# Building of the one-hot destination matrices for aggregation, split between VectorE and ScalarE

A Trainium2 kernel in raw Bass, reviewed for correctness before it was run.

## The reference

~~~python
import numpy as np
import jax
import jax.numpy as jnp
def _softmax(x, axis=-1):
    return jax.nn.softmax(x, axis=axis)
def _gelu(x):
    return jax.nn.gelu(x, approximate=True)
def _silu(x):
    return jax.nn.silu(x)
def _sigmoid(x):
    return jax.nn.sigmoid(x)
def _layernorm(x, axis=-1, eps=1e-05):
    m = jnp.mean(x, axis=axis, keepdims=True)
    v = jnp.var(x, axis=axis, keepdims=True)
    return (x - m) / jnp.sqrt(v + eps)
def _scatter_add(tgt, idx, src, axis=0):
    return tgt.at[idx].add(src)
def _segment_sum(src, seg, n):
    return jax.ops.segment_sum(src, seg, n)
kernel_name = 'mk_gnn_preln_d1_gnn_r8_884bc8'
def setup_inputs(seed: int=0):
    np.random.seed(seed)
    _w = jnp.asarray
    def _rec_inputs():
        import jax
        import jax.numpy as jnp
        _gk = jax.random.key(seed)
        x = -0.000202 + 1 * jax.random.normal(jax.random.fold_in(_gk, 1), (12500, 128), jnp.float32)
        src = jax.random.randint(jax.random.fold_in(_gk, 2), (400000,), 0, 12500, jnp.int32)
        dst = jnp.minimum((12500 * jax.random.uniform(jax.random.fold_in(_gk, 3), (400000,)) ** 2.0).astype(jnp.int32), 99999)
        _o = jnp.argsort(dst, stable=True)
        src = src[_o]
        dst = dst[_o]
        edge_attr_32 = 0.000196303 + 1.00016 * jax.random.normal(jax.random.fold_in(_gk, 13), (400000, 32), jnp.float32)
        edge_weight1 = jax.random.uniform(jax.random.fold_in(_gk, 14), (400000, 1), jnp.float32, 0.0, 1)
        node_vec1 = jax.random.uniform(jax.random.fold_in(_gk, 15), (12500, 1), jnp.float32, 0.0, 1)
        return (x, src, dst, edge_attr_32, edge_weight1, node_vec1)
    x, src, dst, edge_attr_32, edge_weight1, node_vec1 = _rec_inputs()
    def _L0_gnn_setup():
        import jax, jax.numpy as jnp
        import numpy as np
        N, E = (6250, 100000)
        C, A_ALL, RAD_IN, FC1, FC2 = (128, 256, 32, 64, 64)
        H, AH, VH = (8, 16, 16)
        def _radial_mlp(x, w1, b1, w2, b2, w3, b3):
            x = jax.nn.silu(x @ w1 + b1)
            x = jax.nn.silu(x @ w2 + b2)
            return x @ w3 + b3
        def _smooth_leaky_relu(x, a=0.2):
            return 0.5 * (1.0 + a) * x + 0.5 * (1.0 - a) * x * (2.0 * jax.nn.sigmoid(x) - 1.0)
        def _segment_softmax(scores, seg, num_segments):
            m = jax.ops.segment_max(scores, seg, num_segments=num_segments)
            m = jnp.where(jnp.isfinite(m), m, 0.0)
            e = jnp.exp(scores - m[seg])
            s = jax.ops.segment_sum(e, seg, num_segments=num_segments)
            return e / (s[seg] + 1e-16)
        key = jax.random.key(seed)
        ks = jax.random.split(key, 16)
        def g(k, shape):
            scale = 1.0 / np.sqrt(shape[0])
            return jax.random.normal(k, shape, dtype=jnp.float32) * scale
        return {'node_input': jax.random.normal(ks[0], (N, C), dtype=jnp.float32), 'node_attr': jnp.ones((N, 1), jnp.float32), 'edge_attr': jax.random.uniform(ks[1], (E, 1), dtype=jnp.float32), 'edge_scalars': jax.random.normal(ks[2], (E, RAD_IN), dtype=jnp.float32), 'edge_src': jax.random.randint(ks[3], (E,), 0, N, dtype=jnp.int32), 'edge_dst': jax.random.randint(ks[4], (E,), 0, N, dtype=jnp.int32), 'batch': jnp.zeros((N,), jnp.int32), 'w_src': g(ks[5], (C, C)), 'b_src': jnp.zeros((C,), jnp.float32), 'w_dst': g(ks[6], (C, C)), 'fc_w1': g(ks[7], (RAD_IN, FC1)), 'fc_b1': jnp.zeros((FC1,), jnp.float32), 'fc_w2': g(ks[8], (FC1, FC2)), 'fc_b2': jnp.zeros((FC2,), jnp.float32), 'fc_w3': g(ks[9], (FC2, C)), 'fc_b3': jnp.zeros((C,), jnp.float32), 'w_sep': g(ks[10], (C, A_ALL)), 'b_sep': jnp.zeros((A_ALL,), jnp.float32), 'alpha_dot': jax.random.normal(ks[11], (1, H, AH), dtype=jnp.float32) * np.sqrt(2.0 / (H * AH)), 'w_proj': g(ks[12], (H * VH, C)), 'b_proj': jnp.zeros((C,), jnp.float32)}
    _L0_gnn_all = _L0_gnn_setup()
    _L0_gnn_in = {k: v for k, v in _L0_gnn_all.items() if k in ('w_src', 'b_src', 'w_dst', 'fc_w1', 'fc_b1', 'fc_w2', 'fc_b2', 'fc_w3', 'fc_b3', 'w_sep', 'b_sep', 'alpha_dot', 'w_proj', 'b_proj')}
    del _L0_gnn_all
    return {'x': x, 'src': src, 'dst': dst, 'edge_attr_32': edge_attr_32, 'edge_weight1': edge_weight1, 'node_vec1': node_vec1, 'L0_gnn_w_src': _L0_gnn_in['w_src'], 'L0_gnn_b_src': _L0_gnn_in['b_src'], 'L0_gnn_w_dst': _L0_gnn_in['w_dst'], 'L0_gnn_fc_w1': _L0_gnn_in['fc_w1'], 'L0_gnn_fc_b1': _L0_gnn_in['fc_b1'], 'L0_gnn_fc_w2': _L0_gnn_in['fc_w2'], 'L0_gnn_fc_b2': _L0_gnn_in['fc_b2'], 'L0_gnn_fc_w3': _L0_gnn_in['fc_w3'], 'L0_gnn_fc_b3': _L0_gnn_in['fc_b3'], 'L0_gnn_w_sep': _L0_gnn_in['w_sep'], 'L0_gnn_b_sep': _L0_gnn_in['b_sep'], 'L0_gnn_alpha_dot': _L0_gnn_in['alpha_dot'], 'L0_gnn_w_proj': _L0_gnn_in['w_proj'], 'L0_gnn_b_proj': _L0_gnn_in['b_proj']}
def reference(x, src, dst, edge_attr_32, edge_weight1, node_vec1, L0_gnn_w_src, L0_gnn_b_src, L0_gnn_w_dst, L0_gnn_fc_w1, L0_gnn_fc_b1, L0_gnn_fc_w2, L0_gnn_fc_b2, L0_gnn_fc_w3, L0_gnn_fc_b3, L0_gnn_w_sep, L0_gnn_b_sep, L0_gnn_alpha_dot, L0_gnn_w_proj, L0_gnn_b_proj):
    import jax
    import jax.numpy as jnp
    def _L0_gnn_ref(node_input, node_attr, edge_attr, edge_scalars, edge_src, edge_dst, batch, w_src, b_src, w_dst, fc_w1, fc_b1, fc_w2, fc_b2, fc_w3, fc_b3, w_sep, b_sep, alpha_dot, w_proj, b_proj):
        import jax, jax.numpy as jnp
        import numpy as np
        N, E = (6250, 100000)
        C, A_ALL, RAD_IN, FC1, FC2 = (128, 256, 32, 64, 64)
        H, AH, VH = (8, 16, 16)
        def _radial_mlp(x, w1, b1, w2, b2, w3, b3):
            x = jax.nn.silu(x @ w1 + b1)
            x = jax.nn.silu(x @ w2 + b2)
            return x @ w3 + b3
        def _smooth_leaky_relu(x, a=0.2):
            return 0.5 * (1.0 + a) * x + 0.5 * (1.0 - a) * x * (2.0 * jax.nn.sigmoid(x) - 1.0)
        def _segment_softmax(scores, seg, num_segments):
            m = jax.ops.segment_max(scores, seg, num_segments=num_segments)
            m = jnp.where(jnp.isfinite(m), m, 0.0)
            e = jnp.exp(scores - m[seg])
            s = jax.ops.segment_sum(e, seg, num_segments=num_segments)
            return e / (s[seg] + 1e-16)
        n_nodes = node_input.shape[0]
        n_edges = edge_src.shape[0]
        msg_src = node_input @ w_src + b_src
        msg_dst = node_input @ w_dst
        message = msg_src[edge_src] + msg_dst[edge_dst]
        rad_w = _radial_mlp(edge_scalars, fc_w1, fc_b1, fc_w2, fc_b2, fc_w3, fc_b3)
        message = message * edge_attr * rad_w
        message = message @ w_sep + b_sep
        msg_h = message.reshape(n_edges, H, AH + VH)
        alpha = _smooth_leaky_relu(msg_h[:, :, :AH])
        value = msg_h[:, :, AH:]
        score = jnp.einsum('ehk,ahk->eh', alpha, alpha_dot)
        att = _segment_softmax(score, edge_dst, n_nodes)[..., None]
        out = jax.ops.segment_sum(value * att, edge_dst, num_segments=n_nodes)
        out = out.reshape(n_nodes, H * VH)
        return out @ w_proj + b_proj
    batch0 = jnp.zeros((12500,), jnp.int32)
    h = jnp.maximum(_layernorm(x, axis=-1), 0.0)
    x = x + _L0_gnn_ref(h, node_vec1, edge_weight1, edge_attr_32, src, dst, batch0, L0_gnn_w_src, L0_gnn_b_src, L0_gnn_w_dst, L0_gnn_fc_w1, L0_gnn_fc_b1, L0_gnn_fc_w2, L0_gnn_fc_b2, L0_gnn_fc_w3, L0_gnn_fc_b3, L0_gnn_w_sep, L0_gnn_b_sep, L0_gnn_alpha_dot, L0_gnn_w_proj, L0_gnn_b_proj)
    return x
_drawn_inputs = setup_inputs
def setup_inputs(seed=0):
    import zlib
    import numpy as np
    out = dict(_drawn_inputs(seed))
    spreads = {'L0_gnn_b_src': (0.0, 0.8),
     'L0_gnn_fc_b1': (0.0, 0.8),
     'L0_gnn_fc_b2': (0.0, 0.304),
     'L0_gnn_fc_b3': (0.0, 0.1),
     'L0_gnn_b_sep': (0.0, 0.1),
     'L0_gnn_b_proj': (0.0, 0.1)}
    factors = {'L0_gnn_alpha_dot': 8.0}
    for name, (base, spread) in spreads.items():
        noise = np.random.default_rng([zlib.crc32(name.encode()), seed]).standard_normal(out[name].shape)
        drawn = base * np.exp(spread * noise) if base else spread * noise
        out[name] = jnp.asarray(drawn.astype(out[name].dtype))
    for name, factor in factors.items():
        out[name] = (out[name] * factor).astype(out[name].dtype)
    return out
~~~

## The kernel before

This version passed the check below.

Parts that the change does not touch are left out, as marked.

~~~python
import concourse.bass as bass
from concourse import mybir
from contextlib import ExitStack
P = 128
N, E, C = 12500, 400000, 128
RAD, FC = 32, 64
H, AH = 8, 16
NB = -(-N // P)
CE = 2 * P
REL_W = CE // 2
ROW_W = REL_W + CE
TE = 2 * CE
SUB = TE // P
NT = -(-E // CE)
G = 16
LAG = 30
NI = -(-(NT + NB - 1) // (2 * G)) * 2 * G
NTILE = NI // 2
NG = NTILE // G
TPAD = NI - NB + 1
EPAD = TPAD * CE
NK = NI // P
STEP = 2 ** (G - 1)
RW = 4
RSRC, RDST, REA = 0, 1, 2
HV = AH + 1
AW = H * HV
EC = E // P
BIG = 1e30
PARTS = 2
FAR = -1e6
SS = 5
NS = E // (SS * P)
NQ = -(-EPAD // TE)
# ... lines 35 to 51 left out
def gnn_kernel(nc, x, src, dst, edge_attr, edge_weight, w_src, b_src, w_dst, fc_w1, fc_b1, fc_w2, fc_b2,
               fc_w3, fc_b3, w_sep, b_sep, alpha_dot, w_proj, b_proj, attr_t, out):
    f32, i32, bf16, f32r = mybir.dt.float32, mybir.dt.int32, mybir.dt.bfloat16, mybir.dt.float32r
    ALU = mybir.AluOpType
    ACT = mybir.ActivationFunctionType
    ctx = ExitStack()
    def sb(name, shape, dt=f32):
        return ctx.enter_context(nc.sbuf_tensor(name, shape, dt))
    def dram(name, shape, dt=f32):
        return nc.dram_tensor(name, shape, dt, kind="Internal").ap()
# ... lines 62 to 83 left out
    with ctx:
# ... lines 85 to 110 left out
        z_ps = ctx.enter_context(nc.psum_tensor("z_ps", [P, 2, 512], f32))
        xT_ps = ctx.enter_context(nc.psum_tensor("xT_ps", [P, 512], f32))
        a_ps = ctx.enter_context(nc.psum_tensor("a_ps", [P, 512], f32))
        v_ps = ctx.enter_context(nc.psum_tensor("v_ps", [P, 512], f32))
        sc_ps = ctx.enter_context(nc.psum_tensor("sc_ps", [P, 512], f32))
        rad_ps = ctx.enter_context(nc.psum_tensor("rad_ps", [P, 2, 512], f32))
        PS = [z_ps[:, 0]] + [v[:, :] for v in (xT_ps, a_ps, v_ps, sc_ps)] + [z_ps[:, 1], rad_ps[:, 0], rad_ps[:, 1]]
        node_stage = ctx.enter_context(ExitStack())
        xs = node_stage.enter_context(nc.sbuf_tensor("xs", [P, NB, C], f32))
        wnode = node_stage.enter_context(nc.sbuf_tensor("wnode", [P, 2 * C], f32))
        bsrc = node_stage.enter_context(nc.sbuf_tensor("bsrc", [P, C], f32))
        XA, XZ = 32, 64
        s_x = [node_stage.enter_context(nc.semaphore(f"x_in{n}")) for n in range(3)]
        s_w = node_stage.enter_context(nc.semaphore("node_weights_in"))
        dst_next = node_stage.enter_context(nc.sbuf_tensor("dst_next", [P, EC + 1], f32))
        far = node_stage.enter_context(nc.sbuf_tensor("far", [1, EPAD - E], f32))
        zeros = node_stage.enter_context(nc.sbuf_tensor("zeros", [1, EPAD - E], f32))
        firsts = node_stage.enter_context(nc.sbuf_tensor("firsts", [1, NT - 1], f32))
        s_est = node_stage.enter_context(nc.semaphore("edges_stored"))
        tail = N - (NB - 1) * P
        with ExitStack() as part, nc.Block() as block:
            def tb(name, shape, dt=f32):
                return part.enter_context(nc.sbuf_tensor(name, shape, dt))
            def ts(name):
                return part.enter_context(nc.semaphore(name))
# ... lines 136 to 205 left out
        with ExitStack() as part, nc.Block() as block:
            def tb(name, shape, dt=f32):
                return part.enter_context(nc.sbuf_tensor(name, shape, dt))
            def ts(name):
                return part.enter_context(nc.semaphore(name))
# ... lines 211 to 243 left out
            def _(sp):
                flag = sp.value_load(unsorted[0:1, 0:1], min_val=0, max_val=1)
                with sp.If(flag == 1):
                    sp.wait_ge(s_est, 96)
                    for n, moving, n_digit, n_ops, free, loaded, vec, prod, (scat, go) in loops:
                        with sp.Fori(0, NS) as t:
# ... lines 250 to 254 left out
                            else:
                                sp.dma_start(keys[:, :, :], subtiles(records_by_low)[bass.ds(t, 1)].rearrange("o p s f -> p (o s) f")).then_inc(loaded, 16)
                            if moving:
                                rows = subtiles(edge_attr if n == 0 else attrs_by_low)
                                sp.dma_start(moved[:, :, :], rows[bass.ds(t, 1)].rearrange("o p s f -> p (o s) f")).then_inc(loaded, 16)
                    sp.wait_ge(s_c2, 2)
                    sp.dma_start(attrs[E:NQ * TE, :].rearrange("(p j) f -> p (j f)", p=P), no_rows[:, :]).then_inc(s_ain, 16)
                    sp.wait_ge(s_ain, 16)
                    sp.wait_ge(s_sorted, 1)
                    with sp.Fori(0, NQ) as t:
# ... lines 265 to 267 left out
                        sp.wait_ge(s_aTs, t + 1)
                        sp.dma_start(attr_t_sorted[bass.ds(2 * t, 2)].rearrange("c f e -> (c f) e"), rows_t[:, :]).then_inc(s_ast, 16)
                    sp.dma_start(firsts[:, :], dst_s[1:NT, 0:1].rearrange("t a -> a t"),
                                 allow_slow_non_contiguous=True).then_inc(s_est, 16)
# ... lines 272 to 304 left out
            def _(dve):
                flag = dve.value_load(unsorted[0:1, 0:1], min_val=0, max_val=1)
                with dve.If(flag == 1):
# ... lines 308 to 313 left out
                    for n, moving, n_digit, n_ops, free, loaded, vec, prod, (scat, go) in loops:
# ... lines 315 to 323 left out
                        with dve.Fori(0, NS) as t:
                            dve.wait_ge(loaded, (t + 1) * 16 * ((3 if n == 0 else 1) + int(moving)))
                            for s in range(SS):
                                def done(ins, k):
# ... lines 328 to 368 left out
        with ExitStack() as part, nc.Block() as block:
            def tb(name, shape, dt=f32):
                return part.enter_context(nc.sbuf_tensor(name, shape, dt))
            def ts(name):
                return part.enter_context(nc.semaphore(name))
            S = 7
# ... lines 375 to 435 left out
            RS, CI = 10, 7
# ... lines 437 to 444 left out
            def _(sp):
# ... lines 446 to 479 left out
                for b in range(NB):
# ... lines 481 to 487 left out
                    if b == NB - 2:
                        sp.wait_ge(s_line, 16)
                        sp.wait_ge(s_word, 3)
                        sp.dma_start(lines[:, :, 0:NI], per_item.unsqueeze(0)).then_inc(s_line, 16)
                sp.dma_start(pen_rows[NI:NI + 1, :], pen[0:1, 0]).then_inc(s_out[0], 16)
                sp.wait_ge(s_pens, 4)
# ... lines 494 to 500 left out
            def _(pool):
# ... lines 502 to 505 left out
                def gather_rows(k):
# ... lines 507 to 515 left out
                    pool.indirect_dma_start(drow[:, u, 0:1], None, flat(dst_s).rearrange("(e a) -> e a", a=1),
                                            bass.IndirectOffsetOnAxis(ap=prev_c[:, k:k + 1], axis=0)).then_inc(s_dg[u], 16)
                    pool.indirect_dma_start(src_g[:, u], None, src_s, at).then_inc(s_sg[u], 16)
                    pool.indirect_dma_start(ea_g[:, u], None, ea_s, at).then_inc(s_eg[u], 16)
# ... lines 520 to 522 left out
            def _(dve):
# ... lines 524 to 570 left out
                dve.memset(table[:, :, NI:NI + 2], 0.0)
                dve.tensor_tensor(keep[:, 1:NI], blocks[:, 1:NI], blocks[:, 0:NI - 1], ALU.is_equal).then_inc(s_word, 1)
                dve.memset(keep[:, 0:1], 0.0)
                dve.tensor_copy(moves[:, :, 0], blocks[0:1, :].rearrange("o (w i) -> o w i", i=G)[:, :, 0]).then_inc(s_word, 1)
# ... lines 575 to 689 left out
            def _(act):
# ... lines 691 to 695 left out
                def norm(b):
                    need(act, s_hT, b - 1)
                    act.activation(h[:, b % 2, :], xs[:, b, :], ACT.Relu, bias=shift[:, b:b + 1], scale=rstd[:, b:b + 1]).then_inc(s_h, 1)
                def copy_hT(b):
                    act.wait_ge(s_hT, b + 1)
# ... lines 701 to 779 left out
        with ExitStack() as part, nc.Block() as block:
            def tb(name, shape, dt=f32):
                return part.enter_context(nc.sbuf_tensor(name, shape, dt))
            def ts(name):
                return part.enter_context(nc.semaphore(name))
            U, R, V = 4, 4, 32
            KS = 21
            AHEAD = U - 1
            UA = 8
            AHEAD_A = UA - 1
            NPAIR = NTILE // 2
            X1, X2, XF = 2 * AW, 2 * AW + 32, 2 * AW + 64
            attr = tb("attr", [P, UA, P])
            win = tb("win", [P, U, 2, PARTS, C], f32r)
            rows_bc = tb("rows_bc", [P, 2, 4, ROW_W])
            idx = tb("idx", [P, 2, 2 * G], i32)
            gath = tb("gath", [P, U, SUB, C])
            hotT = tb("hotT", [P, 4, TE], f32r)
            h1 = tb("h1", [P, 2, CE])
            h2 = tb("h2", [P, 2, 2, P])
            apart = tb("apart", [P, 4, CE])
            row_below = tb("row_below", [P, 1])
            spare = tb("spare", [P, 1])
            rads = tb("rads", [P, 4, TE])
            msgT = tb("msgT", [P, 2, TE])
            sil = tb("sil", [P, 8, TE])
            vals = tb("vals", [P, V, SUB, H, HV])
            hot = tb("hot", [P, 4, SUB, P])
            wval = tb("wval", [P, 4, SUB, H, HV])
            run = tb("run", [P, R, 2, AW])
            rescaled = tb("rescaled", [P, AW])
            mask = tb("mask_g", [P, TE], bf16)
            pen = tb("pen_g", [P, TE + 2], bf16)
            row_pen = tb("row_pen", [H, 2 * G])
            rel_first = tb("rel_first", [H, 1])
            shifted = tb("shifted", [P, TE])
            fwd = tb("fwd", [P, TE])
            bwd = tb("bwd", [P, TE])
            ends = tb("ends", [P, 2 * G])
            ends_h = tb("ends_h", [H, 2 * G])
            carry = tb("carry", [H, 38])
            drop = tb("drop", [H, 1])
            drop_w = tb("drop_w", [H, H])
            drop_hot = tb("drop_hot", [H, P])
            carried = tb("carried", [P, 2, G])
            carry_in = tb("carry_in", [P, 2])
            wT = tb("wT", [P, SUB, P])
            factor = tb("factor", [P, H])
            s_attr = [ts(f"attr_in{u}") for u in range(UA // 2)]
            s_rows = [ts(f"edge_rows_in{u}") for u in range(2)]
            s_gath = [ts(f"gathered{u}") for u in range(U)]
            s_idx = [ts(f"indices_in{n}") for n in range(2)]
            s_rst = [ts(f"run_stored{r}") for r in range(2)]
            s_pm, s_go, s_clear = ts("masks_in"), ts("gathers_begun"), ts("cleared")
            s_z1, s_h1, s_z2, s_h2, s_rad, s_rads = ts("z1_done"), ts("h1_done"), ts("z2_done"), ts("h2_done"), ts("rad_done"), ts("rad_scaled")
            s_hotT, s_D, s_xT, s_msg = ts("hotT_done"), ts("dst_rows_done"), ts("xT_done"), ts("message_done")
            s_a, s_sil, s_al, s_v, s_vout = ts("alpha_in_done"), ts("silu_done"), ts("alpha_done"), ts("values_done"), ts("values_copied")
            s_sc, s_hot, s_wv, s_agg, s_run = ts("scores_done"), ts("hot_done"), ts("weighted"), ts("aggregated"), ts("run_done")
            s_soft = ts("softmax_steps")
            s_x1, s_x2, s_exp, s_wp, s_wT = ts("ends_by_head"), ts("carries_by_row"), ts("exp_done"), ts("weights_turned"), ts("weights_by_edge")
            s_fp = ts("factor_product")
            s_apart = ts("places_apart")
            def there(t):
                return not isinstance(t, int) or 0 <= t < NTILE
            def group(n):
                return not isinstance(n, int) or 0 <= n < NG
            def later(g, j, d):
                return g + (j + d) // G, (j + d) % G
            def edges(v):
                return v.rearrange("(t i) e -> t (i e)", i=2)
            pen_by_row = bass.AP(tensor=pen_rows.tensor, offset=pen_rows.offset,
                                 ap=[[G * TE, NG], [TE, 4], [4 * TE, 4], [1, TE + 1]])
            mask_by_row = mask_rows.rearrange("(n q a i) e -> n a q (i e)", q=4, a=4, i=2)
            @block.sync
            def _(sp):
                at = {}
                to_come = {}
                def steer_to(g, j):
                    half = j % (G // 2)
                    if half == 0:
                        at["word"] = sp.value_load(steer[0:1, bass.ds(2 * g + j // (G // 2), 1)], min_val=0, max_val=NB * STEP - 1)
                        at["block"] = at["word"] // STEP
                        for m in range(1, 2 * half):
                            at["block"] = at["block"] + (at["word"] // 2 ** (m - 1)) % 2
                    out = []
                    for i in range(2):
                        m = 2 * half + i
                        if m:
                            at["block"] = at["block"] + (at["word"] // 2 ** (m - 1)) % 2
                        at["block"] = nc.s_assert_within(sp.snap(at["block"]), 0, NB - 1, skip_runtime_bounds_check_because="there are NB blocks")
                        chunk = nc.s_assert_within(2 * (G * g + j) + i - at["block"], 0, TPAD - 1,
                                                   skip_runtime_bounds_check_because="the numbers of an item's chunk and block add up to its own")
                        out.append((chunk, at["block"]))
                    return out
                def load_attr(g, j, attr_v):
                    t = G * g + j
                    u = t % UA
                    items = steer_to(g, j)
                    if t >= UA and t % 2 == 0:
                        need(sp, s_z1, (t - UA) // 2 + 1)
                    rows = slice(2 * RAD * (j % 2), 2 * RAD * (j % 2 + 1))
                    for i, (c, b) in enumerate(items):
                        sp.dma_start(attr[rows, 2 * (u // 2) + i], attr_v[bass.ds(c, 1)].rearrange("o f e -> (o f) e")).then_inc(s_attr[u // 2], 16)
                    to_come[t] = [b for c, b in items]
                def load(g, j):
# ... lines 885 to 888 left out
                    for i, b in enumerate(to_come.pop(t)):
                        sp.dma_start(win[:, u, i].rearrange("p n c -> p (n c)").bitcast(f32),
                                     msg_dst[bass.ds(b, 1)].rearrange("o p c -> p (o c)")).then_inc(s_rows[k % 2], 16)
                    if t % 2 == 0:
                        need(sp, s_rads, k - 1)
                        sp.dma_start(rows_bc[:, k % 2].rearrange("p i w -> p (i w)"),
                                     edge_rows.rearrange("(k i) w -> k (i w)", i=4)[bass.ds(k, 1), :].broadcast_to((P, 4 * ROW_W))).then_inc(s_rows[k % 2], 16)
                def load_masks(n):
                    need(sp, s_soft, KS * n - 1)
                    for a in range(4):
                        rows = slice(32 * a, 32 * (a + 1))
                        sp.dma_start(mask[rows, :],
                                     mask_by_row[bass.ds(n, 1), a].rearrange("o q e -> (o q) e").unsqueeze(1).broadcast_to((4, H, TE))).then_inc(s_pm, 16)
                        sp.dma_start(pen[rows, 0:TE + 1],
                                     pen_by_row[bass.ds(n, 1), a].rearrange("o q e -> (o q) e").unsqueeze(1).broadcast_to((4, H, TE + 1))).then_inc(s_pm, 16)
                    sp.dma_start(row_pen[:, :], row_pens[bass.ds(n, 1), :].broadcast_to((H, 2 * G))).then_inc(s_pm, 16)
                    sp.dma_start(rel_first[:, :], per_item[2:3, :].rearrange("o (n i) -> (o n) i", i=2 * G)[bass.ds(n, 1), 0:1].broadcast_to((H, 1)),
                                 allow_slow_non_contiguous=True).then_inc(s_pm, 16)
# ... lines 907 to 911 left out
                def stepper(attr_v):
                    def step(g, j):
# ... lines 914 to 918 left out
                        if there(t) and j == 1:
                            if not (isinstance(g, int) and g == 0):
                                sp.wait_ge(s_gath[U - 1], 64 * U * g)
                                sp.dma_start(idx[:, 1], idx_rows[bass.ds(2 * g + 1, 1)].rearrange("o p c -> p (o c)")).then_inc(s_idx[1], 16)
                        if there(t) and j == 9 and group(g + 1):
                            sp.wait_ge(s_gath[U - 1], 64 * U * g + 128)
                            sp.dma_start(idx[:, 0], idx_rows[bass.ds(2 * g + 2, 1)].rearrange("o p c -> p (o c)")).then_inc(s_idx[0], 16)
                        if group(g) and j == 14:
                            load_masks(g)
# ... lines 928 to 944 left out
            def _(pool):
                def gather(g, j):
# ... lines 947 to 952 left out
                    for s in range(SUB):
                        at = SUB * (j % 8) + s
                        pool.indirect_dma_start(gath[:, u, s], None, msg_src,
                                                bass.IndirectOffsetOnAxis(ap=idx[:, j // 8, at:at + 1], axis=0)).then_inc(s_gath[u], 16)
                stream(pool, gather, NG)
            @block.vector
            def _(dve):
                def soft(n, j):
# ... lines 961 to 987 left out
                    elif j == 8:
# ... lines 989 to 991 left out
                        dve.tensor_tensor(carried[:, :, :], rad_ps[:, 0, X2:X2 + 2 * G].rearrange("p (w n) -> p w n", n=G),
                                          sel[:, :].unsqueeze(1).broadcast_to((P, 2, G)), ALU.mult).then_inc(s_soft, 1)
                        dve.wait_ge(s_soft, k + 12)
                        dve.tensor_reduce(carry_in[:, :], carried[:, :, :], mybir.AxisListType.X, ALU.add).then_inc(s_soft, 1)
# ... lines 996 to 1005 left out
                    elif j == 12:
                        dve.wait_ge(s_exp, n + 1)
                        dve.tensor_scalar(drop[:, :], drop[:, :], -1.0, None, ALU.add).then_inc(s_soft, 1)
                        dve.tensor_scalar(drop_hot[:, :], iota_row[0:H, :], rel_first[:, :], None, ALU.is_equal).then_inc(s_soft, 1)
                        dve.wait_ge(s_soft, k + 18)
                        dve.tensor_scalar(drop_w[:, :], ident[0:H, 0:H], drop[:, :], None, ALU.mult).then_inc(s_soft, 1)
                def scale_rad(g, j):
                    t = G * g + j
                    k = t // 2
                    dve.wait_ge(s_rows[k % 2], 80 * (k // 2) + 80)
                    dve.wait_ge(s_rad, k + 1)
                    dve.scalar_tensor_tensor(rads[:, j % 4:j % 4 + 2].rearrange("p n (i e) -> p (n i) e", i=2),
                                             rad_ps[:, :, :].rearrange("p n (i e) -> p (n i) e", i=2), b3[:, :],
                                             rows_bc[:, k % 2, :, REL_W:ROW_W], ALU.add, ALU.mult).then_inc(s_rads, 1)
                def mark(g, j):
                    a = G * g + j
                    u = j % 4
                    if a + LAG - 2 >= NTILE:
                        need(dve, s_agg, a - 2)
                    dve.tensor_tensor(hot[:, u:u + 2].rearrange("p n s q -> p (n s) q"), iota_row[:, :].unsqueeze(1).broadcast_to((P, 2 * SUB, P)),
                                      rel_tab[:, bass.ds(SUB * a, 2 * SUB)].unsqueeze(2).broadcast_to((P, 2 * SUB, P)), ALU.is_equal).then_inc(s_hot, 1)
                def weigh(g, j):
                    a = G * g + j
                    u = j % 4
                    if a + LAG - 1 >= NTILE:
                        need(dve, s_agg, a - 2)
                        if j == 0:
                            dve.wait_ge(s_wT, g + 1)
                    slot = G * (g % 2) + j
                    at = 32 * (j % 4) + H * (j // 4)
                    product = dve.tensor_tensor(wval[:, u], vals[:, slot], wT[:, :, at:at + H].unsqueeze(3).broadcast_to((P, SUB, H, HV)), ALU.mult)
                    if j % 2:
                        product.then_inc(s_wv, 1)
                def accumulate(g, j):
                    a = G * g + j
                    r = j % R
                    dve.wait_ge(s_agg, a + 1)
                    if j % 2:
                        need(dve, s_run, 2 * a)
                    before = run[:, (j - 1) % R, 1]
                    if j == 0:
                        dve.wait_ge(s_soft, KS * g + KS)
                        dve.tensor_tensor(rescaled[:, :].rearrange("p (h k) -> p h k", h=H), before.rearrange("p (h k) -> p h k", h=H),
                                          factor[:, :].unsqueeze(2).broadcast_to((P, H, HV)), ALU.mult).then_inc(s_clear, 1)
                        dve.wait_ge(s_clear, g + 2)
                        before = rescaled[:, :]
                    if j % 2 == 0:
                        need(dve, s_rst[r // 2], 16 * (4 * g + j // R))
                    dve.scalar_tensor_tensor(run[:, r, 0], before, keep[:, bass.ds(2 * a, 1)], rad_ps[:, j % 2, 0:AW],
                                             ALU.mult, ALU.add).then_inc(s_run, 1)
                    dve.wait_ge(s_run, 2 * a + 1)
                    dve.scalar_tensor_tensor(run[:, r, 1], run[:, r, 0], keep[:, bass.ds(2 * a + 1, 1)], rad_ps[:, j % 2, AW:2 * AW],
                                             ALU.mult, ALU.add).then_inc(s_run, 1)
                def step(g, j):
                    t = G * g + j
                    if there(t):
                        dve.wait_ge(s_xT, t + 1)
                        if j % 2 == 0:
                            dve.wait_ge(s_rads, t // 2 + 1)
                        dve.tensor_tensor(msgT[:, j % 2], xT_ps[:, :], rads[:, j % 4], ALU.mult).then_inc(s_msg, 1)
                    if j % 2 == 0:
                        if there(t + 2 - LAG):
                            mark(*later(g, j, 2 - LAG))
                        if there(t - LAG):
                            accumulate(*later(g, j, -LAG))
                            accumulate(*later(g, j, 1 - LAG))
                    else:
                        if there(t + 1 - LAG):
                            weigh(*later(g, j, 1 - LAG))
                        if there(t + 1):
                            scale_rad(*later(g, j, 1))
                        if there(t + 2 - LAG):
                            weigh(*later(g, j, 2 - LAG))
                    if group(g - 1) and j not in (6, 8):
                        soft(g - 1, j)
                    if there(t):
                        dve.wait_ge(s_sil, t + 1)
                        dve.scalar_tensor_tensor(sil[:, j % 8], a_ps[:, :], 0.25, sil[:, j % 8], ALU.mult, ALU.add).then_inc(s_al, 1)
                    if group(g - 1) and j in (6, 8):
                        soft(g - 1, j)
                    if group(g - 1) and j == 12:
                        dve.wait_ge(s_fp, g)
                        dve.tensor_scalar(factor[:, :], rad_ps[:, 0, XF:XF + H], 1.0, None, ALU.add).then_inc(s_soft, 1)
# ... lines 1089 to 1095 left out
            def _(act):
                def first(k):
                    act.wait_ge(s_z1, k + 1)
                    act.activation(h1[:, :, :], z_ps[:, :, 0:CE], ACT.Silu, bias=b1[:, :]).then_inc(s_h1, 1)
                def second(k):
                    if k + 1 < NPAIR:
                        act.wait_ge(s_z1, k + 2)
                    else:
                        act.wait_ge(s_z2, k + 1)
                    act.activation(h2[:, :, :, :].rearrange("p i r e -> p r i e"), z_ps[:, :, CE:2 * CE].rearrange("p r (i e) -> p r i e", i=2),
                                   ACT.Silu, bias=b2[:, :]).then_inc(s_h2, 1)
                def measure(g, j):
                    k = (G * g + j) // 2
                    act.wait_ge(s_rows[k % 2], 80 * (k // 2) + 80)
                    act.activation(apart[:, :, :], rows_bc[:, k % 2, :, 0:REL_W].bitcast(bf16), ACT.Square, bias=row_below[:, :]).then_inc(s_apart, 1)
                def prepare_hotT(g, j):
                    act.wait_ge(s_apart, (G * g + j) // 2 + 2)
                    act.activation(hotT[:, j % 4:j % 4 + 2].rearrange("p n (i e) -> p (n i) e", i=2), apart[:, :, :], ACT.Relu, bias=1.0, scale=-1.0).then_inc(s_hotT, 1)
                def copy_values(g, j):
                    t = G * g + j
                    act.wait_ge(s_v, t + 1)
                    act.activation(vals[:, G * (g % 2) + j, :, :, 0:AH], v_ps[:, :].rearrange("p (s h k) -> p s h k", s=SUB, h=H), ACT.Copy).then_inc(s_vout, 1)
                def step(g, j):
                    t = G * g + j
                    if there(t - 1):
                        copy_values(*later(g, j, -1))
                    if j % 2 and there(t + 1):
                        prepare_hotT(*later(g, j, 1))
                    if group(g - 1) and j == 12:
                        n = g - 1
                        act.wait_ge(s_wp, n + 1)
                        act.activation(wT[:, :, :].rearrange("p s n -> p (s n)"), v_ps[:, :], ACT.Copy).then_inc(s_wT, 1)
                    if there(t):
                        act.wait_ge(s_a, t + 1)
                        act.activation(sil[:, j % 8], a_ps[:, :], ACT.Silu, bias=ba[:, :]).then_inc(s_sil, 1)
                    if j % 2 and there(t + 3):
                        second((t + 3) // 2)
                        if there(t + 5):
                            first((t + 5) // 2)
                    if group(g - 1) and j == 11:
                        n = g - 1
                        act.wait_ge(s_soft, KS * n + 17)
                        act.activation(shifted[:, :], shifted[:, :], ACT.Exp)
                        act.activation(drop[:, :], drop[:, :], ACT.Exp).then_inc(s_exp, 1)
                        act.activation(spare[:, :], row_below[:, :], ACT.Silu)
                    if j % 2 == 0 and there(t + 2):
                        measure(*later(g, j, 2))
                act.activation(row_below[:, :], row_number[:, :], ACT.Copy, scale=-1.0).then_inc(s_apart, 1)
                act.wait_ge(s_apart, 1)
                measure(0, 0)
                prepare_hotT(0, 0)
                first(0)
                second(0)
                first(1)
                second(1)
                first(2)
                stream(act, step)
            @block.tensor
            def _(pe):
                def z1(k):
                    u = k % (UA // 2)
                    pe.wait_ge(s_attr[u], 64 * (k // (UA // 2)) + 64)
                    for n in range(2):
                        rows = slice(FC * n, FC * (n + 1))
                        for r in range(2):
                            last = pe.matmul(z_ps[FC * r:FC * (r + 1), n, 0:CE], lhsT=w1[rows, r, rows],
# ... lines 1162 to 1171 left out
                def radial(k):
                    if k + 1 < NPAIR:
                        pe.wait_ge(s_h1, k + 2)
                    else:
                        pe.wait_ge(s_h2, k + 1)
                    for n in range(2):
                        rows = slice(FC * n, FC * (n + 1))
                        last = pe.matmul(rad_ps[:, n, :], lhsT=w3[rows, :], rhs=h2[rows].rearrange("p i r e -> p (i r e)"), start=True, stop=True, tile_position=(FC * n, 0))
                    last.then_inc(s_rad, 1)
                def dst_part(g, j):
                    t = G * g + j
                    if j % 2 == 0:
                        pe.wait_ge(s_hotT, t // 2 + 1)
                    for i in range(2):
                        cols = slice(CE * i, CE * (i + 1))
                        for n in range(PARTS):
                            last = pe.matmul(xT_ps[:, cols], lhsT=win[:, j % U, i, n], rhs=hotT[:, j % 4, cols],
                                             start=(i == 0 and n == 0), stop=False, skip_group_check=True)
                    last.then_inc(s_D, 1)
                def aggregate(g, j):
                    a = G * g + j
                    if j % 2 == 0:
                        pe.wait_ge(s_wv, a // 2 + 1)
                    for i in range(2):
                        for r in range(2):
                            s = 2 * i + r
                            last = pe.matmul(rad_ps[:, j % 2, AW * i:AW * (i + 1)], lhsT=hot[:, j % 4, s], rhs=wval[:, j % 4, s].rearrange("p h k -> p (h k)"),
                                             start=(r == 0), stop=(r == 1))
                    last.then_inc(s_agg, 1)
                def scores(g, w):
                    pe.wait_ge(s_al, G * g + 4 * w + 4)
                    if w == 0:
                        need(pe, s_soft, KS * (g - 1) + 1)
                    for a in range(4):
                        last = pe.matmul(sc_ps[32 * a:32 * a + 32, :], lhsT=adot[:, w], rhs=sil[:, (4 * w + a) % 8], start=(w == 0), stop=(w == 3),
                                         tile_position=(0, 32 * a), skip_group_check=True)
                    last.then_inc(s_sc, 1)
                def soft(n, j):
                    if j == 6:
                        pe.wait_ge(s_soft, KS * n + 5)
                        pe.matmul(rad_ps[0:H, 0, X1:X1 + 2 * G], lhsT=head_of[:, :], rhs=ends[:, :], start=True, stop=True).then_inc(s_x1, 1)
                    elif j == 8:
# ... lines 1214 to 1216 left out
                    elif j == 12:
                        pe.wait_ge(s_exp, n + 1)
                        need(pe, s_vout, min(G * (n + 1) + j, NTILE))
                        for s in range(SUB):
                            last = pe.transpose(v_ps[:, s * P:(s + 1) * P], shifted[:, s * P:(s + 1) * P], ident[:, :])
                        last.then_inc(s_wp, 1)
# ... lines 1223 to 1228 left out
                def step(g, j):
                    t = G * g + j
                    q = j % 2
                    if there(t):
                        pe.wait_ge(s_gath[j % U], 64 * (4 * g + j // U) + 64)
                        for s in range(SUB):
                            last = pe.matmul(xT_ps[:, s * P:(s + 1) * P], lhsT=gath[:, j % U, s], rhs=ident[:, :], is_transpose=True,
                                             start=False, stop=True, skip_group_check=True)
# ... lines 1237 to 1284 left out
        with ExitStack() as part, nc.Block() as block:
            def tb(name, shape, dt=f32):
                return part.enter_context(nc.sbuf_tensor(name, shape, dt))
            def ts(name):
                return part.enter_context(nc.semaphore(name))
            S, NP, CH = 7, NB // 2, 14
# ... lines 1291 to 1307 left out
            def load_sums(eng, q, i):
                u = q % S
                last = eng.value_load(last_item[0:1, 2 * q + i:2 * q + i + 1], min_val=0, max_val=NI - 1)
                need(eng, s_mean, 2 * (q - S + 1))
                eng.dma_start(agg[:, u, i].rearrange("p h k -> p (h k)"), sums[bass.ds(last, 1)].rearrange("o p c -> p (o c)")).then_inc(s_in[u], 16)
            @block.sync
            def _(sp):
# ... lines 1315 to 1330 left out
            def _(pool):
                pool.wait_ge(s_bw, 5)
                for q in range(NP):
                    pair = rows_x[:, 2 * q:2 * q + 2]
                    pool.wait_ge(s_mean, 2 * q + 2)
                    pool.tensor_tensor(shared[:, q % 2], bias_out[:, :].unsqueeze(1).broadcast_to((P, 2, C)),
                                       share[:, q % S].unsqueeze(2).broadcast_to((P, 2, C)), ALU.mult).then_inc(s_bias, 1)
                    pool.wait_ge(s_bias, 2 * q + 1)
                    pool.wait_ge(s_xb, q // (CH // 2) + 1)
                    pool.tensor_tensor(pair, pair, shared[:, q % 2], ALU.add).then_inc(s_bias, 1)
            @block.vector
            def _(dve):
# ... lines 1343 to 1356 left out
                def divide(q):
# ... lines 1358 to 1360 left out
                    dve.tensor_tensor(mean[:, u].rearrange("p i (h k) -> p (i h) k", h=H), agg[:, u, :, :, 0:AH].rearrange("p i h k -> p (i h) k"),
                                      den[:, u].rearrange("p i h -> p (i h)").unsqueeze(2).broadcast_to((P, 2 * H, AH)), ALU.mult).then_inc(s_mean, 1)
                    need(dve, s_bias, 2 * (q - S) + 1)
                    dve.tensor_tensor(share[:, u], agg[:, u, :, 0, AH], den[:, u, :, 0], ALU.mult).then_inc(s_mean, 1)
# ... lines 1365 to 1372 left out
                for q in range(NP):
# ... lines 1374 to 1378 left out
                    if q % (CH // 2) == 0:
                        c = q // (CH // 2)
                        chunk = rows_x[:, CH * c:CH * (c + 1)]
                        dve.wait_ge(s_x[c % 3], 16 * (c // 3 + 1) if c < NB // CH - 1 else 16 * (c // 3 + 2))
                        dve.tensor_tensor(chunk, chunk, bproj[:, :].unsqueeze(1).broadcast_to((P, CH, C)), ALU.add).then_inc(s_xb, 1)
                    if q > 1:
                        finish(q - 2)
# ... lines 1386 to 1426 left out
_INS = ["x", "src", "dst", "edge_attr_32", "edge_weight1", "L0_gnn_w_src", "L0_gnn_b_src", "L0_gnn_w_dst",
        "L0_gnn_fc_w1", "L0_gnn_fc_b1", "L0_gnn_fc_w2", "L0_gnn_fc_b2", "L0_gnn_fc_w3", "L0_gnn_fc_b3",
        "L0_gnn_w_sep", "L0_gnn_b_sep", "L0_gnn_alpha_dot", "L0_gnn_w_proj", "L0_gnn_b_proj"]
def kernel(**inputs):
# ... lines 1431 to 1436 left out
    for name in _INS:
# ... lines 1438 to 1441 left out
        args.append(nc.dram_tensor(f"in_{name}", a.shape, _mybir.dt.from_np(a.dtype), kind="ExternalInput").ap())
# ... lines 1443 to 1446 left out
    args.append(nc.dram_tensor("in_edge_attr_t", a.shape, _mybir.dt.from_np(a.dtype), kind="ExternalInput").ap())
    out = nc.dram_tensor("out", (N, C), _mybir.dt.float32, kind="ExternalOutput").ap()
# ... lines 1449 to 1452 left out
~~~

## The change

The one-hot matrices `hot`, which aggregate weighted values by destination node, were built on VectorE for two tiles at a time. The change leaves the even tile of each pair on VectorE and moves the odd tile to ScalarE. ScalarE squares the distance between the node index and `rel_tab`, then takes `Relu(1 - d²)`, which is one on a match and zero otherwise. Two new semaphores order the scratch tile `near` and hand the odd matrix to TensorE, taking load off VectorE.

~~~diff
--- before.py
+++ after.py
@@ -799,8 +799,9 @@
             h2 = tb("h2", [P, 2, 2, P])
             apart = tb("apart", [P, 4, CE])
             row_below = tb("row_below", [P, 1])
             spare = tb("spare", [P, 1])
+            near = tb("near", [P, SUB, P])
             rads = tb("rads", [P, 4, TE])
             msgT = tb("msgT", [P, 2, TE])
             sil = tb("sil", [P, 8, TE])
             vals = tb("vals", [P, V, SUB, H, HV])
@@ -838,8 +839,9 @@
             s_soft = ts("softmax_steps")
             s_x1, s_x2, s_exp, s_wp, s_wT = ts("ends_by_head"), ts("carries_by_row"), ts("exp_done"), ts("weights_turned"), ts("weights_by_edge")
             s_fp = ts("factor_product")
             s_apart = ts("places_apart")
+            s_near, s_mark = ts("nodes_apart"), ts("odd_hot_done")
             def there(t):
                 return not isinstance(t, int) or 0 <= t < NTILE
             def group(n):
                 return not isinstance(n, int) or 0 <= n < NG
@@ -1021,10 +1023,10 @@
                     a = G * g + j
                     u = j % 4
                     if a + LAG - 2 >= NTILE:
                         need(dve, s_agg, a - 2)
-                    dve.tensor_tensor(hot[:, u:u + 2].rearrange("p n s q -> p (n s) q"), iota_row[:, :].unsqueeze(1).broadcast_to((P, 2 * SUB, P)),
-                                      rel_tab[:, bass.ds(SUB * a, 2 * SUB)].unsqueeze(2).broadcast_to((P, 2 * SUB, P)), ALU.is_equal).then_inc(s_hot, 1)
+                    dve.tensor_tensor(hot[:, u], iota_row[:, :].unsqueeze(1).broadcast_to((P, SUB, P)),
+                                      rel_tab[:, bass.ds(SUB * a, SUB)].unsqueeze(2).broadcast_to((P, SUB, P)), ALU.is_equal).then_inc(s_hot, 1)
                 def weigh(g, j):
                     a = G * g + j
                     u = j % 4
                     if a + LAG - 1 >= NTILE:
@@ -1110,8 +1112,16 @@
                     act.activation(apart[:, :, :], rows_bc[:, k % 2, :, 0:REL_W].bitcast(bf16), ACT.Square, bias=row_below[:, :]).then_inc(s_apart, 1)
                 def prepare_hotT(g, j):
                     act.wait_ge(s_apart, (G * g + j) // 2 + 2)
                     act.activation(hotT[:, j % 4:j % 4 + 2].rearrange("p n (i e) -> p (n i) e", i=2), apart[:, :, :], ACT.Relu, bias=1.0, scale=-1.0).then_inc(s_hotT, 1)
+                def mark_odd(g, j):
+                    a = G * g + j + 1
+                    for s in range(SUB):
+                        last = act.activation(near[:, s], iota_row[:, :], ACT.Square, scale=-1.0, bias=rel_tab[:, bass.ds(SUB * a + s, 1)])
+                    last.then_inc(s_near, 1)
+                    act.wait_ge(s_near, a // 2 + 1)
+                    need(act, s_agg, a - 3)
+                    act.activation(hot[:, (j + 1) % 4], near[:, :, :], ACT.Relu, bias=1.0, scale=-1.0).then_inc(s_mark, 1)
                 def copy_values(g, j):
                     t = G * g + j
                     act.wait_ge(s_v, t + 1)
                     act.activation(vals[:, G * (g % 2) + j, :, :, 0:AH], v_ps[:, :].rearrange("p (s h k) -> p s h k", s=SUB, h=H), ACT.Copy).then_inc(s_vout, 1)
@@ -1139,8 +1149,10 @@
                         act.activation(drop[:, :], drop[:, :], ACT.Exp).then_inc(s_exp, 1)
                         act.activation(spare[:, :], row_below[:, :], ACT.Silu)
                     if j % 2 == 0 and there(t + 2):
                         measure(*later(g, j, 2))
+                    if j % 2 == 0 and there(t + 2 - LAG):
+                        mark_odd(*later(g, j, 2 - LAG))
                 act.activation(row_below[:, :], row_number[:, :], ACT.Copy, scale=-1.0).then_inc(s_apart, 1)
                 act.wait_ge(s_apart, 1)
                 measure(0, 0)
                 prepare_hotT(0, 0)
@@ -1191,8 +1203,10 @@
                 def aggregate(g, j):
                     a = G * g + j
                     if j % 2 == 0:
                         pe.wait_ge(s_wv, a // 2 + 1)
+                    else:
+                        pe.wait_ge(s_mark, a // 2 + 1)
                     for i in range(2):
                         for r in range(2):
                             s = 2 * i + r
                             last = pe.matmul(rad_ps[:, j % 2, AW * i:AW * (i + 1)], lhsT=hot[:, j % 4, s], rhs=wval[:, j % 4, s].rearrange("p h k -> p (h k)"),
~~~

## The check

The check is the build for the chip, then a run in the instruction-level simulator with its race detector on. The run must end, and the outputs must be finite and agree with the reference within bounds. The ways it can end:

A. it passes
B. a data race: two accesses to the same memory (SBUF, PSUM or DRAM) that nothing orders, a PSUM bank conflict among them
C. a semaphore race: a wait that different increments can meet, or an increment or clear that is not ordered with a wait and can change what the wait sees
D. deadlock or hang: instructions wait on each other for ever, whether the build finds the cycle, the simulator stops, or the run times out
E. NaN or inf turns up in an output or on the way
F. wrong values: finite, but they differ from the reference by more than the check allows
G. a read of memory that was never written or still holds another tile's data, or an access out of bounds
H. the build refuses the kernel: no space, an operand or instruction that the hardware rules do not allow, or a check of the builder such as low-precision accumulation
I. the chip stops the program with an error

## The review, before the run

Constants: `SUB` = 4, NI = 1664, `NTILE` = 832, `NG` = 52, `LAG` = 30. At even step t, VectorE marks tile e = t-28 and ScalarE marks a = t-27. VectorE weighs both in step t+1.

**`hot`, odd slots.** ScalarE writes `hot[:, (j + 1) % 4]`. Since a = 16g+j+1, this is slot a % 4, the one `aggregate` reads.
- Write to read: there is one `s_mark` increment per pair, and the odd tile waits `pe.wait_ge(s_mark, a // 2 + 1)`. For a = 1 that is 1; for a = 831 it is 416, the last call.
- Reuse: tile a-4 last read the slot. `need(act, s_agg, a - 3)` means tiles 0..a-4 are finished, which is exact.

**`hot`, even slots.** VectorE writes `hot[:, u]` with u in {0, 2} from four columns starting at `SUB * a`. TensorE's `s_wv` wait covers it, because `mark` precedes both `weigh` calls on VectorE. In the loop, the previous even step's `accumulate` already waited for tile e-3. The tail keeps `need(dve, s_agg, a - 2)`.

**`near`, read after write.** The Trainium skill's page "VectorE: DVE Perf Modes" says program order alone does not make a same-engine read-after-write safe, and it reports the same for a ScalarE result. Here the fourth Square increments `s_near` and Relu waits for a//2+1, one per call. Signalling only the last of several instructions follows existing practice, as in `weigh` and the Exp pair.

**`near`, write after read.** This deserves the least trust, since the tile has one buffer. In steady state, Silu(t+1) follows Relu(t) on ScalarE. VectorE waits for that Silu before the message of t+2, and ScalarE waits for `s_a` of t+2 before the next Squares. The order is therefore carried by semaphores.

In the tail this chain is gone. At t = 834, 836 and most later even steps, the Squares directly follow the previous Relu with no wait between. Only ScalarE's in-order execution protects the read. An earlier instruction reading ahead of a later write on one engine should be accepted, but no visible line proves it.

**Deadlock.** TensorE's aggregate of odd a depends on VectorE step a+28. That step follows VectorE's use of Silu(a+27), which is in the same ScalarE step as `mark_odd`. Only `measure` stands between, and it waits for row loads that do not need this aggregate. ScalarE's own wait needs tile a-4, marked two calls earlier. In steady state VectorE's `accumulate` has already waited for it before the message behind `s_a`. At the last softmax, ScalarE step 843 needs work that depends only on marks through step 842. No cycle was found.

**Trip counts.** Early calls are excluded by `there(t + 2 - LAG)`; the first is t = 28 and the last t = 858, in group 53. `stream(act, step)` takes the default length. `stream(pool, gather, NG)` overrides it, so the default presumably covers the lag groups.

**Values.** For integer `rel_tab`, the distance is exact. A match gives Relu(1) = 1; a mismatch squares to at least 1 and gives 0. Even a padding value of `FAR` = -1e6 would square to about 1e12, which is finite. `prepare_hotT` already uses this method.

**Operands.** Square takes [128,128] in and out with a [128,1] bias. A column taken with `bass.ds` as a pointer scalar already works on VectorE through `keep[:, bass.ds(2 * a, 1)]`. The ScalarE form is new among the visible lines. `rel_tab` and `iota_row` come from earlier blocks.

**Space.** The block's tiles add up to about 181,000 bytes per partition, and `near` adds 2,048. With `rel_tab` (13,312 if fp32), `keep` (6,656 if fp32) and weights, the total is roughly 209,000. The Trainium skill's page "SBUF — State Buffer" gives about 208 KiB usable, or 212,992 bytes. It should fit, though the hidden allocations leave some doubt.

Chances: A 75%, B 10%, C 1%, D 3%, E 1%, F 2%, G 1%, H 6%, I 1%.
Forecast: A

## The result

The version failed with a data race.

~~~text
RaceCondition: Single-core race (core 0)
WRITE(near) without proper synchronization with prior op READ(near) which is Activation instruction #5851, but this WRITE is only synchronized with Activation instructions through #5850.
Prior Instruction I-113562 : ACT Activation wait:S[aggregated]>=802 out=[dt.float32@hot_set+512:[[2048, 128], [1, 512]]] in=[dt.float32@near_set:[[512, 128], [1, 512]], 1, -1, 0] func=ActivationFunctionType.Relu  update:S[odd_hot_done]++1
Current Instruction I-113563 : ACT Activation out=[dt.float32@near_set:[[512, 128], [1, 128]]] in=[dt.float32@iota_row_set:[[128, 128], [1, 128]], dt.float32@rel_tab_set+3228:[[3328, 128], [1, 1]], -1, 0] func=ActivationFunctionType.Square 
~~~

## The repair

A later version passed the same check. Against the failing version:

~~~diff
--- before.py
+++ after.py
@@ -1109,18 +1109,19 @@
                 def measure(g, j):
                     k = (G * g + j) // 2
                     act.wait_ge(s_rows[k % 2], 80 * (k // 2) + 80)
                     act.activation(apart[:, :, :], rows_bc[:, k % 2, :, 0:REL_W].bitcast(bf16), ACT.Square, bias=row_below[:, :]).then_inc(s_apart, 1)
                 def prepare_hotT(g, j):
                     act.wait_ge(s_apart, (G * g + j) // 2 + 2)
                     act.activation(hotT[:, j % 4:j % 4 + 2].rearrange("p n (i e) -> p (n i) e", i=2), apart[:, :, :], ACT.Relu, bias=1.0, scale=-1.0).then_inc(s_hotT, 1)
                 def mark_odd(g, j):
                     a = G * g + j + 1
+                    need(act, s_mark, a // 2)
                     for s in range(SUB):
                         last = act.activation(near[:, s], iota_row[:, :], ACT.Square, scale=-1.0, bias=rel_tab[:, bass.ds(SUB * a + s, 1)])
                     last.then_inc(s_near, 1)
                     act.wait_ge(s_near, a // 2 + 1)
                     need(act, s_agg, a - 3)
                     act.activation(hot[:, (j + 1) % 4], near[:, :, :], ACT.Relu, bias=1.0, scale=-1.0).then_inc(s_mark, 1)
                 def copy_values(g, j):
                     t = G * g + j
                     act.wait_ge(s_v, t + 1)
~~~

## Why

**The fault.** `near` has one buffer, and each `mark_odd` call writes it and then reads it. The four Squares fill `near[:, s]`, and the Relu reads `near[:, :, :]`. Of the three orders that ScalarE has to keep here, two are written out. `act.wait_ge(s_near, a // 2 + 1)` holds the Relu behind its Squares, and `need(act, s_agg, a - 3)` protects `hot`. Nothing in the function holds the next call's Squares behind this call's Relu.

**Which calls the message names.** The prior instruction waits for `S[aggregated]>=802`. That is `need(act, s_agg, a - 3)`, so a = 805. The current instruction reads its bias at `rel_tab_set+3228`. With SUB = 4, the address `SUB * a + s` gives a = 807 and s = 0. Since a = t - 27, these are steps t = 832 and t = 834.

**Why there.** NTILE is 832, so `there(t)` is false from t = 832. At t = 833 no branch of ScalarE's `step` is taken: `there(t - 1)`, `there(t + 1)` and `there(t)` are all false, and j = 1 is neither 11 nor 12. At t = 834 only `mark_odd` runs. The first Square for 807 is therefore the next ScalarE instruction after the Relu for 805, which agrees with I-113562 and I-113563. The last wait on ScalarE's own progress was `s_near` ≥ 403, met by the fourth Square of 805. In code order that Square is the activation directly before the Relu, which fits "through #5850" against a Relu numbered #5851.

**Why not earlier.** In full steps ScalarE waits on other engines between two calls, for example `act.wait_ge(s_a, t + 1)`. VectorE in turn waits for `s_sil`, so an order passes back to ScalarE by way of other engines. The run passed the calls before 807 without a report. Some lines of that chain are left out, TensorE's waits on the message among them. Which wait orders the Squares of 805 after the Relu of 803 is not settled by the visible lines.

**The repair.** One line removes the fault: `need(act, s_mark, a // 2)`, placed before the Squares. Each call's Relu increments `s_mark` once, and a is odd, so (a - 1)/2 = `a // 2` Relus come before call a. For a = 807 the threshold is 403. The Relu of 805 makes the 403rd increment (805 // 2 + 1). No other visible line increments `s_mark`, so the count can only mean that those Relus have completed. Because the wait stands in front of all four Squares, it covers the whole tile.

This is a real order between read and write and does not merely silence the check. It cannot close a cycle by itself, because it waits only for an instruction issued earlier on the same engine. The body of `need` is left out; for a = 1 the threshold is 0, which presumably emits no wait.

The other lines in the repair's diff are context. The halved VectorE `mark`, TensorE's `pe.wait_ge(s_mark, a // 2 + 1)`, the slots of `hot` and the Square and Relu arithmetic stayed as they were, and the later version passed.

**Not settled.** The run stopped at its first report. By the code, other calls in the tail up to t = 858 have the same gap; those were not run in the failing version. Two buffers for `near` were not run either.

## On a chip

Nothing shown establishes harm on a chip. The Trainium skill's page "PSUM — Partial Sum Buffer" calls the ScalarE queue strictly first in, first out, and in that order the Relu begins to read `near` before the next Square can begin to write its first quarter, so a clobbered value looks unlikely. No page gives a measurement of a later ScalarE write against an earlier ScalarE read without a semaphore, so safety is not shown either.

## The review in hindsight

The review found the exact place and even the step: "At t = 834, 836 and most later even steps, the Squares directly follow the previous Relu with no wait between." The step that went wrong was the next judgement: "An earlier instruction reading ahead of a later write on one engine should be accepted, but no visible line proves it." It expected that the detector counts program order on one engine as enough for a write after a read, and gave B 10%.

Visible code hinted at the contrary. In the last block GpSimd writes `shared[:, q % 2]` and reads it back. `pool.wait_ge(s_bias, 2 * q + 1)` in trip q-1 requires 2q - 1 increments, which includes the read of trip q-2, so the slot is explicitly free before trip q writes it. There a write after a read on one engine is covered by a semaphore count, though the same wait also serves the read after the write, so it proves no rule of the detector.

The model for `mark_odd`, `measure` with `prepare_hotT` on the single-buffered `apart`, never runs in the tail. Its last write is at t = 828 and its last read at t = 829, because both are guarded by `there` on later tiles. The copy runs on to t = 858. That contrast showed that this reuse in the tail had no precedent there in its model.

The rest held: the counts on `s_mark` and `s_near`, the slots of `hot`, the deadlock reasoning, the values and the space estimate.

## What to carry to other kernels

When a change adds a single-buffered scratch tile that one engine both writes and reads, look for a semaphore on the write that reuses it as well as on the read; the race detector here did not accept program order on ScalarE for a write after a read. Check that order separately in the drain of a software pipeline, where the stages whose waits supplied it by accident no longer run. In this kernel a wait on the reader's own completion count, taken before the first overwrite, made the check pass.
